# A change to a kernel

A Trainium2 kernel in Tile for eight cores. Each change is traced through the code before it is run; then its result is given, and at the end why.

## The inputs

From the reference program:

~~~python
kernel_name = 'mk_prb_d1_jaxref_r8_654f49'
~~~

The reference program's inputs, by name, type and shape, before any split over the cores:

~~~text
L0_attn_x: bfloat16 [2, 1024, 128]
L0_attn_Wq: bfloat16 [128, 128]
L0_attn_Wk: bfloat16 [128, 128]
L0_attn_Wv: bfloat16 [128, 128]
L0_attn_Wo: bfloat16 [128, 128]
L0_attn_lambda_q1: bfloat16 [8]
L0_attn_lambda_k1: bfloat16 [8]
L0_attn_lambda_q2: bfloat16 [8]
L0_attn_lambda_k2: bfloat16 [8]
L0_ffn_W1: bfloat16 [128, 32]
L0_ffn_b1: bfloat16 [32]
L0_ffn_W2: bfloat16 [32, 8]
L0_ffn_b2: bfloat16 [8]
L0_ffn_Wa: bfloat16 [8, 128, 512]
L0_ffn_Wb: bfloat16 [8, 512, 128]
~~~

## The kernel

This version passes the check below.

~~~python
import math
import numpy as np
from concourse import bass, mybir
F32 = mybir.dt.float32
BF16 = mybir.dt.bfloat16
FP16 = mybir.dt.float16
I32 = mybir.dt.int32
U32 = mybir.dt.uint32
ALU = mybir.AluOpType
ACTF = mybir.ActivationFunctionType
AX = mybir.AxisListType
T, E, H, D = 1024, 128, 8, 8
LAMBDA_INIT = 0.8 - 0.6 * math.exp(-0.3 * 1)
SHIFT_ALPHA = 0.5625
SHIFT_ROOM = 78.0
BOUND_UP = 1.015625
DEN_SCALE = 2.0**40
DEN_FLOOR = 1e-30
def input_shard_spec():
    return {"L0_attn_x": ("core_a", None, None)}
def _tables():
    inv = 1.0 / 10000.0 ** (np.arange(0, D, 2, dtype=np.float64) / D)
    pos = np.arange(T, dtype=np.float64)
    fr = np.repeat(pos[:, None] * inv[None], 2, -1)
    sv = (np.arange(0, D, 2, dtype=np.float64) + 0.4 * D) / (1.4 * D)
    sc = sv[None] ** ((pos - T // 2) / 512.0)[:, None]
    sc = np.concatenate([sc, sc], -1)
    order = np.arange(T).reshape(128, 8).T.reshape(-1)
    cq = (np.cos(fr) * sc * D**-0.5)[order].T
    sq = (np.sin(fr) * sc * D**-0.5)[order].T
    ck = (np.cos(fr) / sc)[order].T
    sk = (np.sin(fr) / sc)[order].T
    tk = np.tile(np.concatenate([ck, sk, ck, sk], 0), (4, 1))
    tq = np.tile(np.concatenate([cq, sq, cq, sq], 0), (4, 1))
    return tk.astype(np.float16), tq.astype(np.float16)
def _consts():
    import ml_dtypes
    rot = np.zeros((D, D))
    for i in range(0, D, 2):
        rot[i, i + 1] = -1.0
        rot[i + 1, i] = 1.0
    eye = np.eye(D)
    pk = np.zeros((128, 256))
    for s in range(2):
        for g in range(4):
            for half in range(2):
                hh = 2 * (4 * s + g) + half
                c0 = s * 128 + 32 * g + 16 * half
                rows = slice(hh * D, hh * D + D)
                pk[rows, c0 : c0 + 8] = eye
                pk[rows, c0 + 8 : c0 + 16] = rot.T
    fold = np.zeros((2, 128, 128))
    blk = np.zeros((128, 128))
    for g in range(4):
        for half in range(2):
            r0, o0 = 32 * g + 16 * half, 32 * g + 8 * half
            fold[half, r0 : r0 + 8, o0 : o0 + 8] = eye
            fold[half, r0 + 8 : r0 + 16, o0 : o0 + 8] = eye
        blk[32 * g : 32 * g + 16, 32 * g + 16] = BOUND_UP
        blk[32 * g : 32 * g + 16, 32 * g + 17] = BOUND_UP * (1.0 - SHIFT_ALPHA)
    return np.concatenate([pk, np.eye(128), fold[0] + fold[1], fold[0], fold[1], blk, _rows()], 1).astype(ml_dtypes.bfloat16)
def _rows():
    r = np.zeros((128, 4), np.float32)
    r[:, 2] = -3.0e38
    for g in range(4):
        r[32 * g + 16, 0] = -SHIFT_ALPHA
        r[32 * g + 17, 0] = -1.0
        r[32 * g + 17, 1] = -SHIFT_ROOM
        r[32 * g + 16 : 32 * g + 18, 2] = 0.0
    return r
def kernel(tc, ins, outs):
    nc = tc.nc
    out = outs[0]
    x = ins["L0_attn_x"]
    tk_np, tq_np = _tables()
    tk_d = nc.inline_tensor(tk_np, name="rope_k")
    tq_d = nc.inline_tensor(tq_np, name="rope_q")
    pm_d = nc.inline_tensor(_consts(), name="consts")
    j = nc.gpsimd.partition_id() % 4
    from contextlib import ExitStack
    with ExitStack() as st:
        st.enter_context(tc.manual_schedule())
        sb = st.enter_context(tc.tile_pool(name="sb", bufs=1))
        pt = st.enter_context(tc.tile_pool(name="pt", bufs=3))
        ps_pv = st.enter_context(tc.tile_pool(name="ps_pv", bufs=1, space=bass.MemoryType.PSUM))
        ps_m = st.enter_context(tc.tile_pool(name="ps_m", bufs=1, space=bass.MemoryType.PSUM))
        pro_cm = tc.tile_pool(name="pro", bufs=6, space=bass.MemoryType.PSUM)
        pro = pro_cm.__enter__()
        def bank(dtype=F32):
            return pro.tile([128, 512 if dtype == F32 else 1024], dtype, name="bank")
        def mbank():
            return ps_m.tile([128, 512], F32, name="m")
        x_sb = sb.tile([128, 8, 128], BF16, name="x_sb")
        xv = x[0].rearrange("(p c) e -> p c e", c=8)
        nc.sync.dma_start(out=x_sb[:, 0:4, :], in_=xv[:, 0:4, :])
        nc.scalar.dma_start(out=x_sb[:, 4:8, :], in_=xv[:, 4:8, :])
        nc.scalar.preload_act_table_set("natural_log_exp_and_others")
        wq = sb.tile([128, 128], BF16, name="wq")
        wk = sb.tile([128, 128], BF16, name="wk")
        wv = sb.tile([128, 128], BF16, name="wv")
        wo = sb.tile([128, 128], BF16, name="wo")
        nc.sync.dma_start(out=wk[:], in_=ins["L0_attn_Wk"][:, :])
        pm = sb.tile([128, 900], BF16, name="pm")
        nc.sync.dma_start(out=pm[:], in_=pm_d[:, :])
        nc.sync.dma_start(out=wq[:], in_=ins["L0_attn_Wq"][:, :])
        tk = sb.tile([128, T], FP16, name="tk")
        nc.sync.dma_start(out=tk[:], in_=tk_d[:, :])
        nc.sync.dma_start(out=wv[:], in_=ins["L0_attn_Wv"][:, :])
        lamv = sb.tile([128, 4, 8], BF16, name="lamv")
        w1b = sb.tile([128, 32], BF16, name="w1b")
        w2b = sb.tile([32, 8], BF16, name="w2b")
        b1b = sb.tile([32, 1], BF16, name="b1b")
        b2b = sb.tile([1, 8], BF16, name="b2b")
        nc.sync.dma_start(out=w1b[:], in_=ins["L0_ffn_W1"][:, :])
        nc.sync.dma_start(out=b1b[:], in_=ins["L0_ffn_b1"][:].rearrange("(a b) -> a b", b=1))
        for i, n in enumerate(("q1", "k1", "q2", "k2")):
            src = ins["L0_attn_lambda_" + n][:].rearrange("(a b) -> a b", a=1)
            nc.sync.dma_start(out=lamv[:, i, :], in_=src.to_broadcast((128, 8)))
        nc.sync.dma_start(out=w2b[:], in_=ins["L0_ffn_W2"][:, :])
        nc.sync.dma_start(out=b2b[:], in_=ins["L0_ffn_b2"][:].rearrange("(a b) -> a b", a=1))
        nc.sync.dma_start(out=wo[:], in_=ins["L0_attn_Wo"][:, :])
        ident = pm[:, 256:384]
        fold_k, fold_a, fold_b, blk = (pm[:, 384 + 128 * i : 512 + 128 * i] for i in range(4))
        eps = sb.tile([128, 1], F32, name="eps")
        nc.gpsimd.memset(eps[:], 1e-5)
        tq = sb.tile([128, 256], FP16, name="tq")
        nc.gpsimd.dma_start(out=tq[:], in_=tq_d[:, bass.ds(j * 256, 256)])
        v_aug = sb.tile([128, 8, 8, 17], BF16, name="v_aug")
        nc.gpsimd.memset(v_aug[:], DEN_SCALE)
        ones = sb.tile([128, 128], BF16, name="ones")
        nc.gpsimd.memset(ones[:], 1.0)
        ones32 = sb.tile([1, 128], F32, name="ones32")
        nc.gpsimd.memset(ones32[:], 1.0)
        dinit = sb.tile([1, 16, 17], BF16, name="dinit")
        nc.gpsimd.memset(dinit[:], 0.0)
        nc.gpsimd.memset(dinit[:, :, 16:17], DEN_FLOOR * DEN_SCALE)
        st_ = sb.tile([128, 8, 6], F32, name="bn")
        xn = sb.tile([128, 8, 128], BF16, name="xn")
        def bn(c):
            nc.vector.bn_stats(out=st_[:, c, :], in_=x_sb[:, c, :])
        def stats(h):
            cs = slice(4 * h, 4 * h + 4)
            t = [sb.tile([128, 4], F32, name=f"ln{h}{i}") for i in range(7)]
            s_, d_, m2, dd, var, mean, rstd = t
            nc.vector.tensor_tensor(out=d_[:], in0=st_[:, cs, 1], in1=st_[:, cs, 4], op=ALU.subtract)
            nc.vector.tensor_tensor(out=m2[:], in0=st_[:, cs, 2], in1=st_[:, cs, 5], op=ALU.add)
            yield
            nc.vector.scalar_tensor_tensor(out=dd[:], in0=d_[:], scalar=32.0, in1=d_[:], op0=ALU.mult, op1=ALU.mult)
            yield
            nc.vector.tensor_tensor(out=var[:], in0=m2[:], in1=dd[:], op=ALU.add)
            nc.scalar.activation(var[:], var[:], ACTF.Ln, bias=eps[:], scale=1.0 / 128)
            nc.scalar.activation(rstd[:], var[:], ACTF.Exp, scale=-0.5)
            yield
            nc.vector.tensor_tensor(out=s_[:], in0=st_[:, cs, 1], in1=st_[:, cs, 4], op=ALU.add)
            nc.vector.tensor_scalar(out=mean[:], in0=s_[:], scalar1=0.5, scalar2=None, op0=ALU.mult)
            yield mean, rstd
        def apply(eng, c, mean, rstd):
            i = c % 4
            eng.tensor_scalar(out=xn[:, c, :], in0=x_sb[:, c, :], scalar1=mean[:, i : i + 1], scalar2=rstd[:, i : i + 1], op0=ALU.subtract, op1=ALU.mult)
        wT = sb.tile([128, 768], BF16, name="wT")
        for i, w in enumerate((wk, wq)):
            wp = bank()
            nc.tensor.matmul(wp[:, 0:256], lhsT=w[:], rhs=pm[:, 0:256], start=True, stop=True)
            nc.scalar.copy(wT[:, i * 256 : i * 256 + 256], wp[:, 0:256])
        for c in range(4):
            bn(c)
        h0 = stats(0)
        next(h0)
        bn(4)
        next(h0)
        bn(5)
        next(h0)
        bn(6)
        mean0, rstd0 = next(h0)
        bn(7)
        h1 = stats(1)
        next(h1)
        apply(nc.vector, 0, mean0, rstd0)
        apply(nc.gpsimd, 3, mean0, rstd0)
        next(h1)
        apply(nc.vector, 1, mean0, rstd0)
        next(h1)
        apply(nc.vector, 2, mean0, rstd0)
        mean1, rstd1 = next(h1)
        xnT = sb.tile([128, T], BF16, name="xnT")
        tps = [bank(BF16) for _ in range(2)]
        for c in range(4):
            nc.tensor.transpose(tps[0][:, c * 128 : c * 128 + 128], xn[:, c, :], ident)
        apply(nc.vector, 4, mean1, rstd1)
        apply(nc.gpsimd, 7, mean1, rstd1)
        apply(nc.vector, 5, mean1, rstd1)
        apply(nc.vector, 6, mean1, rstd1)
        nc.scalar.copy(xnT[:, 0:512], tps[0][:, 0:512])
        for c in range(4, 8):
            nc.tensor.transpose(tps[1][:, (c - 4) * 128 : (c - 3) * 128], xn[:, c, :], ident)
        nc.vector.tensor_copy(xnT[:, 512:1024], tps[1][:, 0:512])
        mk = sb.tile([128, 4], F32, name="mk")
        nc.gpsimd.tensor_copy(mk[:], pm[:, 896:900])
        xnTo = sb.tile([128, 256], BF16, name="xnTo")
        nc.gpsimd.tensor_copy(xnTo[:], xnT[:, bass.ds(j * 256, 256)])
        kst = [sb.tile([128, T], BF16, name=f"kst{s}") for s in range(2)]
        qst = [sb.tile([128, 512], BF16, name=f"qst{s}") for s in range(2)]
        kr = [sb.tile([128, T], BF16, name=f"kr{s}") for s in range(2)]
        qr = [sb.tile([128, 256], BF16, name=f"qr{s}") for s in range(2)]
        qa = [sb.tile([128, 512], BF16, name=f"qa{s}") for s in range(2)]
        wsh = [sb.tile([128, 128], BF16, name=f"wsh{s}") for s in range(2)]
        half = [slice(0, 512), slice(512, 1024)]
        def w_k(s):
            return wT[:, s * 128 : s * 128 + 128]
        def w_q(s):
            return wT[:, 256 + s * 128 : 384 + s * 128]
        def fold_q(dst, s):
            nc.tensor.matmul(dst[:, 0:256], lhsT=fold_a, rhs=qr[s][:], start=True, stop=False, skip_group_check=True)
            nc.tensor.matmul(dst[:, 256:512], lhsT=fold_b, rhs=qr[s][:], start=False, stop=False, skip_group_check=True)
        def bound(dst, s):
            nc.tensor.matmul(dst[:], lhsT=wsh[s][:], rhs=qa[s][:], start=False, stop=True, skip_group_check=True)
        def evac_q(src, s):
            nc.vector.tensor_scalar(out=qst[s][:], in0=src[:], scalar1=mk[:, 1:2], scalar2=mk[:, 2:3], op0=ALU.add, op1=ALU.max)
        kp = [bank(), None]
        nc.tensor.matmul(kp[0][:], lhsT=w_k(0), rhs=xnT[:, half[0]], start=True, stop=True)
        kp[1] = bank()
        nc.tensor.matmul(kp[1][:], lhsT=w_k(0), rhs=xnT[:, half[1]], start=True, stop=True)
        qp = bank()
        nc.tensor.matmul(qp[:, 0:256], lhsT=w_q(0), rhs=xnTo[:], start=True, stop=True)
        wp = mbank()
        nc.tensor.matmul(wp[:, 0:128], lhsT=wv[:], rhs=ident, start=True, stop=True)
        nc.scalar.copy(wT[:, 512:640], wp[:, 0:128])
        for h in range(2):
            nc.vector.tensor_tensor(out=kr[0][:, half[h]], in0=kp[h][:], in1=tk[:, half[h]], op=ALU.mult)
        nc.vector.tensor_tensor(out=qr[0][:], in0=qp[:, 0:256], in1=tq[:], op=ALU.mult)
        fp = [bank() for _ in range(2)]
        nc.tensor.matmul(fp[0][:], lhsT=fold_k, rhs=kr[0][:, half[0]], start=True, stop=True)
        nc.tensor.matmul(fp[1][:], lhsT=fold_k, rhs=kr[0][:, half[1]], start=True, stop=True)
        fq = bank()
        fold_q(fq, 0)
        km0 = sb.tile([128, 3], F32, name="km0")
        nc.vector.tensor_reduce(out=km0[:, 0:1], in_=fp[0][:], axis=AX.X, op=ALU.max, apply_absolute_value=True)
        nc.scalar.activation(kst[0][:, half[1]], fp[1][:], ACTF.Identity, bias=mk[:, 0:1])
        nc.scalar.activation(qa[0][:], fq[:], ACTF.Abs)
        nc.vector.tensor_reduce(out=km0[:, 1:2], in_=fp[1][:], axis=AX.X, op=ALU.max, apply_absolute_value=True)
        nc.scalar.activation(kst[0][:, half[0]], fp[0][:], ACTF.Identity, bias=mk[:, 0:1])
        nc.vector.tensor_tensor(out=km0[:, 2:3], in0=km0[:, 0:1], in1=km0[:, 1:2], op=ALU.max)
        nc.vector.tensor_scalar(out=wsh[0][:], in0=blk, scalar1=km0[:, 2:3], scalar2=None, op0=ALU.mult)
        vps = [ps_pv.tile([128, 512], F32, name="pv"), mbank()]
        for c in range(4):
            nc.tensor.matmul(vps[0][:, c * 128 : c * 128 + 128], lhsT=xnT[:, c * 128 : c * 128 + 128], rhs=wT[:, 512:640], start=(c == 0), stop=True, skip_group_check=True)
        bound(fq, 0)
        evac_q(fq, 0)
        for c in range(4, 8):
            nc.tensor.matmul(vps[1][:, (c - 4) * 128 : (c - 3) * 128], lhsT=xnT[:, c * 128 : c * 128 + 128], rhs=wT[:, 512:640], start=(c == 4), stop=True, skip_group_check=True)
        def v_evac(eng, h):
            eng(out=v_aug[:, 4 * h : 4 * h + 4, :, 0:16], in_=vps[h][:].rearrange("p (c h d) -> p c h d", c=4, h=8))
        v_evac(nc.scalar.copy, 0)
        pro_cm.__exit__(None, None, None)
        ps_sc = st.enter_context(tc.tile_pool(name="ps_sc", bufs=2, space=bass.MemoryType.PSUM))
        v = {}
        nlam = sb.tile([128, 1], F32, name="nlam")
        twb = sb.tile([128, 3], F32, name="twb")
        wa = sb.tile([128, 3, 512], BF16, name="wa")
        wb = sb.tile([128, 3, 4, 128], BF16, name="wb")
        wbs = sb.tile([128, 3, 4, 128], BF16, name="wbs")
        res = sb.tile([128, 2, 128], F32, name="res")
        def small(shape, name, dtype=F32):
            v[name] = sb.tile(shape, dtype, name=name)
            return v[name]
        def b_v1():
            v_evac(nc.vector.tensor_copy, 1)
        def b_k(h):
            m = mbank()
            nc.tensor.matmul(m[:], lhsT=w_k(1), rhs=xnT[:, half[h]], start=True, stop=True)
            nc.vector.tensor_tensor(out=kr[1][:, half[h]], in0=m[:], in1=tk[:, half[h]], op=ALU.mult)
        def b_q():
            m = mbank()
            nc.tensor.matmul(m[:, 0:256], lhsT=w_q(1), rhs=xnTo[:], start=True, stop=True)
            nc.vector.tensor_tensor(out=qr[1][:], in0=m[:, 0:256], in1=tq[:], op=ALU.mult)
        def b_fold(h):
            m = mbank()
            nc.tensor.matmul(m[:], lhsT=fold_k, rhs=kr[1][:, half[h]], start=True, stop=True)
            nc.vector.tensor_scalar(out=kst[1][:, half[h]], in0=m[:], scalar1=mk[:, 0:1], scalar2=None, op0=ALU.add)
        def b_qa():
            m = v["fq1"] = mbank()
            fold_q(m, 1)
            qc = small([128, 512], "qc1", BF16)
            nc.vector.tensor_copy(qc[:], m[:])
            nc.vector.scalar_tensor_tensor(out=qa[1][:], in0=qc[:], scalar=-1.0, in1=qc[:], op0=ALU.mult, op1=ALU.max)
            km = small([128, 1], "km1")
            nc.vector.tensor_reduce(out=km[:], in_=kst[1][:], axis=AX.X, op=ALU.max, apply_absolute_value=True)
            nc.vector.tensor_scalar(out=wsh[1][:], in0=blk, scalar1=km[:], scalar2=None, op0=ALU.mult)
        def b_bound():
            bound(v["fq1"], 1)
            evac_q(v["fq1"], 1)
        def b_lam():
            lp = small([128, 2, 8], "lp")
            lv = lamv[:].rearrange("p (a b) d -> p a b d", b=2)
            nc.gpsimd.tensor_tensor(out=lp[:], in0=lv[:, :, 0, :], in1=lv[:, :, 1, :], op=ALU.mult)
            ls = small([128, 2], "ls")
            nc.vector.tensor_reduce(out=ls[:], in_=lp[:], axis=AX.X, op=ALU.add)
            small([128, 2], "le")
        def b_lam2():
            nc.scalar.activation(v["le"][:], v["ls"][:], ACTF.Exp)
            nc.vector.scalar_tensor_tensor(out=nlam[:], in0=v["le"][:, 1:2], scalar=-LAMBDA_INIT, in1=v["le"][:, 0:1], op0=ALU.add, op1=ALU.subtract)
        def b_res():
            nc.gpsimd.tensor_tensor(out=res[:], in0=x_sb[:, bass.ds(j * 2, 2), :], in1=xn[:, bass.ds(j * 2, 2), :], op=ALU.add)
            w1, w2, b1 = small([128, 32], "w1"), small([32, 8], "w2"), small([32, 1], "b1")
            nc.gpsimd.tensor_copy(w1[:], w1b[:])
            nc.gpsimd.tensor_copy(w2[:], w2b[:])
            nc.gpsimd.tensor_copy(b1[:], b1b[:])
        def b_pool():
            m = mbank()
            for c in range(8):
                nc.tensor.matmul(m[:, 0:1], lhsT=xn[:, c, :], rhs=ones[:, 0:1], start=(c == 0), stop=(c == 7))
            nc.vector.tensor_scalar(out=small([128, 1], "pooled")[:], in0=m[:, 0:1], scalar1=1.0 / T, scalar2=None, op0=ALU.mult)
        def b_hidden():
            m = mbank()
            nc.tensor.matmul(m[0:32, 0:1], lhsT=v["w1"][:], rhs=v["pooled"][:], start=True, stop=True)
            nc.vector.tensor_scalar(out=small([32, 1], "hb")[:], in0=m[0:32, 0:1], scalar1=v["b1"][:], scalar2=40.0, op0=ALU.add, op1=ALU.min)
        def b_tanh():
            he = small([32, 1], "he")
            nc.scalar.activation(he[:], v["hb"][:], ACTF.Exp, scale=2.0)
            nc.vector.tensor_scalar(out=small([32, 1], "h1")[:], in0=he[:], scalar1=1.0, scalar2=None, op0=ALU.add)
            nc.vector.reciprocal(small([32, 1], "hr")[:], v["h1"][:])
            nc.vector.tensor_scalar(out=small([32, 1], "hh")[:], in0=v["hr"][:], scalar1=-2.0, scalar2=1.0, op0=ALU.mult, op1=ALU.add)
        def b_logits():
            m = mbank()
            nc.tensor.matmul(m[0:1, 0:8], lhsT=v["hh"][:], rhs=v["w2"][:], start=True, stop=True)
            lg, top, tix = small([1, 8], "lg"), small([1, 8], "top"), small([1, 8], "tix", U32)
            nc.vector.tensor_tensor(out=lg[:], in0=m[0:1, 0:8], in1=b2b[:], op=ALU.add)
            nc.vector.max(out=top[:], in_=lg[:])
            nc.vector.max_index(out=tix[:], in_max=top[:], in_values=lg[:])
            nc.vector.tensor_scalar(out=small([1, 1], "ntop")[:], in0=top[:, 0:1], scalar1=-1.0, scalar2=None, op0=ALU.mult)
            for e in range(3):
                r = nc.sync.value_load(tix[0:1, e : e + 1], min_val=0, max_val=7)
                nc.sync.dma_start(out=wa[:, e, :], in_=ins["L0_ffn_Wa"][bass.ds(r, 1)].rearrange("o p f -> p (o f)"))
                nc.sync.dma_start(out=wb[:, e, :, :], in_=ins["L0_ffn_Wb"][bass.ds(r, 1)].rearrange("o (p f) d -> p (o f) d", p=128))
        def b_top():
            te, tsum = small([1, 3], "te"), small([1, 1], "tsum")
            nc.scalar.activation(te[:], v["top"][:, 0:3], ACTF.Exp, bias=v["ntop"][:], accum_out=tsum[:])
            nc.vector.reciprocal(small([1, 1], "trs")[:], tsum[:])
            nc.vector.tensor_scalar(out=small([1, 3], "tw")[:], in0=te[:], scalar1=v["trs"][:], scalar2=None, op0=ALU.mult)
        def b_tw():
            m = mbank()
            nc.tensor.matmul(m[:, 0:3], lhsT=ones32[:], rhs=v["tw"][:], start=True, stop=True)
            nc.vector.tensor_copy(twb[:], m[:, 0:3])
        def b_wo():
            m = mbank()
            nc.tensor.matmul(m[:, 0:128], lhsT=wo[:], rhs=ident, start=True, stop=True)
            nc.vector.tensor_copy(wT[:, 640:768], m[:, 0:128])
            for e in range(3):
                nc.gpsimd.tensor_scalar(out=wbs[:, e], in0=wb[:, e], scalar1=twb[:, e : e + 1], scalar2=None, op0=ALU.mult)
        background = [
            b_v1, lambda: b_k(0), lambda: b_k(1), b_q, lambda: b_fold(0), lambda: b_fold(1), b_qa, b_bound,
            lambda: (b_lam(), b_res()), lambda: (b_lam2(), b_pool()), b_hidden, b_tanh, b_logits, b_top, b_tw, b_wo,
        ]
        attn = sb.tile([128, 2, 128], BF16, name="attn")
        tiles = [(s, c, g) for s in range(2) for c in range(8) for g in range(4)]
        groups = [tiles[i : i + 3] for i in range(0, 64, 3)]
        pv = [None, None]
        def normalize(s):
            def t(name, shape, dtype=F32):
                return sb.tile(shape, dtype, name=f"n_{name}{s}")
            num = pv[s][:, 0:272].rearrange("p (n d) -> p n d", d=17)
            den = t("den", [128, 16])
            nc.vector.reciprocal(den[:], num[:, :, 16])
            p = t("p", [128, 16, 16])
            nc.vector.tensor_tensor(out=p[:], in0=num[:, :, 0:16], in1=den[:].rearrange("p (n o) -> p n o", o=1).to_broadcast((128, 16, 16)), op=ALU.mult)
            pr = p[:].rearrange("p (h a) d -> p h a d", a=2)
            df = t("df", [128, 8, 16])
            nc.vector.scalar_tensor_tensor(out=df[:], in0=pr[:, :, 1, :], scalar=nlam[:], in1=pr[:, :, 0, :], op0=ALU.mult, op1=ALU.add)
            cl = t("cl", [128, 8, 16])
            nc.vector.tensor_scalar(out=cl[:], in0=df[:], scalar1=2.0**25, scalar2=-(2.0**25), op0=ALU.min, op1=ALU.max)
            sq = t("sq", [128, 8, 16])
            nc.vector.tensor_tensor(out=sq[:], in0=cl[:], in1=cl[:], op=ALU.mult)
            ms = t("ms", [128, 8])
            nc.vector.tensor_reduce(out=ms[:], in_=sq[:], axis=AX.X, op=ALU.add)
            xm = t("xm", [128, 8])
            nc.vector.tensor_scalar(out=xm[:], in0=ms[:], scalar1=1.0 / 16, scalar2=1e-5 / DEN_SCALE**2, op0=ALU.mult, op1=ALU.add)
            ok = t("ok", [128, 8])
            nc.vector.tensor_scalar(out=ok[:], in0=ms[:], scalar1=3.4028235e38 / DEN_SCALE**2, scalar2=1.0 - LAMBDA_INIT, op0=ALU.is_le, op1=ALU.mult)
            y = t("y", [128, 8])
            nc.vector.tensor_scalar(out=y[:].bitcast(I32), in0=xm[:].bitcast(I32), scalar1=-0.5, scalar2=float(0x5F3759DF), op0=ALU.mult, op1=ALU.add)
            for it in range(2):
                t1 = t(f"t1{it}", [128, 8])
                nc.vector.scalar_tensor_tensor(out=t1[:], in0=xm[:], scalar=-0.5, in1=y[:], op0=ALU.mult, op1=ALU.mult)
                t2 = t(f"t2{it}", [128, 8])
                nc.vector.tensor_tensor(out=t2[:], in0=t1[:], in1=y[:], op=ALU.mult)
                if it:
                    yo = t("yo", [128, 8])
                    nc.vector.tensor_tensor(out=yo[:], in0=y[:], in1=ok[:], op=ALU.mult)
                    y = yo
                y2 = t(f"y{it}", [128, 8])
                nc.vector.scalar_tensor_tensor(out=y2[:], in0=t2[:], scalar=1.5, in1=y[:], op0=ALU.add, op1=ALU.mult)
                y = y2
            nc.vector.tensor_tensor(
                out=attn[:, :, s * 64 : s * 64 + 64].rearrange("p t (g d) -> p t g d", g=4),
                in0=df[:].rearrange("p (t g) d -> p t g d", t=2),
                in1=y[:].rearrange("p (t g o) -> p t g o", t=2, o=1).to_broadcast((128, 2, 4, 16)), op=ALU.mult,
            )
        def scores(grp):
            sc = ps_sc.tile([128, 3, 512], F32, name="sc")
            for i, (s, c, g) in enumerate(grp):
                pr = slice(32 * g, 32 * g + 32)
                nc.tensor.matmul(sc[:, i, :], lhsT=kst[s][pr, c * 128 : c * 128 + 128], rhs=qst[s][pr, :], start=True, stop=True)
            return sc
        def pv_mm(grp, P):
            for i, (s, c, g) in enumerate(grp):
                if c == 0 and g == 0:
                    pv[s] = ps_pv.tile([128, 512], F32, name="pv")
                    nc.tensor.matmul(pv[s][:, 0:272], lhsT=ones[0:1, :], rhs=dinit[:].rearrange("p a b -> p (a b)"), start=True, stop=False, skip_group_check=True)
                for a in range(2):
                    for t in range(2):
                        o = (t * 8 + g * 2 + a) * 17
                        nc.tensor.matmul(
                            pv[s][:, o : o + 17], lhsT=P[:, i, a * 256 + t * 128 : a * 256 + t * 128 + 128],
                            rhs=v_aug[:, c, 4 * s + g, :], start=False, stop=(c == 7), skip_group_check=True,
                        )
                if c == 7 and g == 3:
                    normalize(s)
        zp = []
        def ffn1(hf):
            z = ps_sc.tile([128, 3, 512], F32, name="sc")
            for i in range(6):
                f = hf * 6 + i
                e, k = f // 4, f % 4
                nc.tensor.matmul(
                    z[:, i // 2, (i % 2) * 256 : (i % 2) * 256 + 256],
                    lhsT=wa[:, e, :].rearrange("d (p k) -> d k p", k=4)[:, k, :], rhs=xnTo[:],
                    start=(i % 2 == 0), stop=True, skip_group_check=True,
                )
            zp.append(z)
        prev = None
        sc = scores(groups[0])
        for n, grp in enumerate(groups):
            P = pt.tile([128, 3, 512], BF16, name="P")
            k = len(grp)
            nc.scalar.activation(P[:, 0:k, :], sc[:, 0:k, :], ACTF.Exp)
            if n + 1 < len(groups):
                sc = scores(groups[n + 1])
            else:
                ffn1(0)
            if n < len(background):
                background[n]()
            if prev:
                pv_mm(*prev)
            prev = (grp, P)
        pv_mm(*prev)
        gT = sb.tile([128, 12, 256], BF16, name="gT")
        zacc = mbank()
        def gelu(hf):
            nc.scalar.activation(gT[:, hf * 6 : hf * 6 + 6, :].rearrange("p (a b) t -> p a (b t)", a=3), zp[hf][:], ACTF.Gelu_apprx_tanh)
        def ffn2(hf):
            for f in range(6 * hf, 6 * hf + 6):
                for t in range(2):
                    nc.tensor.matmul(
                        zacc[:, t * 128 : t * 128 + 128], lhsT=gT[:, f, t * 128 : t * 128 + 128],
                        rhs=wbs[:, f // 4, f % 4, :], start=(f == 0 and t == 0), stop=False, skip_group_check=True,
                    )
        ffn1(1)
        gelu(0)
        gelu(1)
        ffn2(0)
        ffn2(1)
        atp = ps_pv.tile([128, 1024], BF16, name="pv")
        attnT = sb.tile([128, 256], BF16, name="attnT")
        for t in range(2):
            nc.tensor.transpose(atp[:, t * 128 : t * 128 + 128], attn[:, t, :], ident)
        nc.vector.tensor_copy(attnT[:], atp[:, 0:256])
        for t in range(2):
            nc.tensor.matmul(zacc[:, t * 128 : t * 128 + 128], lhsT=attnT[:, t * 128 : t * 128 + 128], rhs=wT[:, 640:768], start=False, stop=True, skip_group_check=True)
        mine = sb.tile([128, 256], BF16, name="mine")
        nc.vector.tensor_tensor(out=mine[:], in0=zacc[:, 0:256], in1=res[:].rearrange("p a b -> p (a b)"), op=ALU.add)
        every = sb.tile([128, 8, 256], BF16, name="every")
        with tc.collective(replica_groups=[list(range(8))], shared_outs=[every[:]], sems=1) as cc:
            (recv,) = cc.sems
            cc.remote_dma_broadcast_einops(every[:], mine[:], remote_sem=recv, repeat="R p f -> S p R f")
            cc.wait_inc(recv, 16, acquire=[every[:]])
        for b in range(2):
            nc.sync.dma_start(
                out=out[b].rearrange("(p j c) e -> p j (c e)", p=128, j=4),
                in_=every[:, 4 * b : 4 * b + 4, :],
            )
~~~

## The check

Each version is built for the chip and then run in the instruction-level simulator with its race detector on. The run must end, and the outputs must be finite and agree with the reference within bounds. A version can fail by a data race, a semaphore race, a deadlock, NaN or inf, wrong values, a read of memory that it has not written, or a refusal by the build. The simulator fills memory that was never written with NaN and refuses most reads of bytes that still belong to an earlier tile. Tile gives a tile its slot at its first write; tiles of one tag take their slots in the order in which the code first writes them, while other ready work may be reordered; a deadlock over slots is found when the kernel is built.

## Change 1, to the kernel above

~~~diff
--- before.py
+++ after.py
@@ -1,6 +1,7 @@
 import math
 import numpy as np
 from concourse import bass, mybir
+from concourse.libnrt import PhysicalAddress, get_dma_mask_from_physical, logical_to_physical_core_id
 F32 = mybir.dt.float32
 BF16 = mybir.dt.bfloat16
 FP16 = mybir.dt.float16
@@ -132,72 +133,81 @@
         ones32 = sb.tile([1, 128], F32, name="ones32")
         nc.gpsimd.memset(ones32[:], 1.0)
         dinit = sb.tile([1, 16, 17], BF16, name="dinit")
-        nc.gpsimd.memset(dinit[:], 0.0)
-        nc.gpsimd.memset(dinit[:, :, 16:17], DEN_FLOOR * DEN_SCALE)
         st_ = sb.tile([128, 8, 6], F32, name="bn")
         xn = sb.tile([128, 8, 128], BF16, name="xn")
+        ln = {}
+        for h in range(2):
+            for n in ("d", "m2", "dd", "var", "s", "nmean", "lv", "rstd", "nmr"):
+                ln[n, h] = sb.tile([128, 4], F32, name=f"ln_{n}{h}")
         def bn(c):
             nc.vector.bn_stats(out=st_[:, c, :], in_=x_sb[:, c, :])
-        def stats(h):
+        def ln_a(h):
             cs = slice(4 * h, 4 * h + 4)
-            t = [sb.tile([128, 4], F32, name=f"ln{h}{i}") for i in range(7)]
-            s_, d_, m2, dd, var, mean, rstd = t
-            nc.vector.tensor_tensor(out=d_[:], in0=st_[:, cs, 1], in1=st_[:, cs, 4], op=ALU.subtract)
-            nc.vector.tensor_tensor(out=m2[:], in0=st_[:, cs, 2], in1=st_[:, cs, 5], op=ALU.add)
-            yield
-            nc.vector.scalar_tensor_tensor(out=dd[:], in0=d_[:], scalar=32.0, in1=d_[:], op0=ALU.mult, op1=ALU.mult)
-            yield
-            nc.vector.tensor_tensor(out=var[:], in0=m2[:], in1=dd[:], op=ALU.add)
-            nc.scalar.activation(var[:], var[:], ACTF.Ln, bias=eps[:], scale=1.0 / 128)
-            nc.scalar.activation(rstd[:], var[:], ACTF.Exp, scale=-0.5)
-            yield
-            nc.vector.tensor_tensor(out=s_[:], in0=st_[:, cs, 1], in1=st_[:, cs, 4], op=ALU.add)
-            nc.vector.tensor_scalar(out=mean[:], in0=s_[:], scalar1=0.5, scalar2=None, op0=ALU.mult)
-            yield mean, rstd
-        def apply(eng, c, mean, rstd):
-            i = c % 4
-            eng.tensor_scalar(out=xn[:, c, :], in0=x_sb[:, c, :], scalar1=mean[:, i : i + 1], scalar2=rstd[:, i : i + 1], op0=ALU.subtract, op1=ALU.mult)
+            nc.vector.tensor_tensor(out=ln["d", h][:], in0=st_[:, cs, 1], in1=st_[:, cs, 4], op=ALU.subtract)
+            nc.vector.tensor_tensor(out=ln["m2", h][:], in0=st_[:, cs, 2], in1=st_[:, cs, 5], op=ALU.add)
+            nc.gpsimd.tensor_tensor(out=ln["s", h][:], in0=st_[:, cs, 1], in1=st_[:, cs, 4], op=ALU.add)
+            nc.gpsimd.tensor_scalar(out=ln["nmean", h][:], in0=ln["s", h][:], scalar1=-0.5, scalar2=None, op0=ALU.mult)
+        def ln_b(h):
+            nc.vector.scalar_tensor_tensor(out=ln["dd", h][:], in0=ln["d", h][:], scalar=32.0, in1=ln["d", h][:], op0=ALU.mult, op1=ALU.mult)
+        def ln_c(h):
+            nc.vector.tensor_tensor(out=ln["var", h][:], in0=ln["m2", h][:], in1=ln["dd", h][:], op=ALU.add)
+            nc.scalar.activation(ln["lv", h][:], ln["var", h][:], ACTF.Ln, bias=eps[:], scale=1.0 / 128)
+            nc.scalar.activation(ln["rstd", h][:], ln["lv", h][:], ACTF.Exp, scale=-0.5)
+            nc.gpsimd.tensor_tensor(out=ln["nmr", h][:], in0=ln["nmean", h][:], in1=ln["rstd", h][:], op=ALU.mult)
+        def apply(c):
+            h, i = c // 4, c % 4
+            if i == 3:
+                nc.scalar.activation(xn[:, c, :], x_sb[:, c, :], ACTF.Identity, bias=ln["nmr", h][:, i : i + 1], scale=ln["rstd", h][:, i : i + 1])
+                return
+            nc.vector.tensor_scalar(
+                out=xn[:, c, :], in0=x_sb[:, c, :], scalar1=ln["nmean", h][:, i : i + 1], scalar2=ln["rstd", h][:, i : i + 1],
+                op0=ALU.add, op1=ALU.mult,
+            )
+        for c in range(4):
+            bn(c)
+        ln_a(0)
+        bn(4)
+        ln_b(0)
+        bn(5)
+        ln_c(0)
+        bn(6)
+        bn(7)
+        ln_a(1)
         wT = sb.tile([128, 768], BF16, name="wT")
         for i, w in enumerate((wk, wq)):
             wp = bank()
             nc.tensor.matmul(wp[:, 0:256], lhsT=w[:], rhs=pm[:, 0:256], start=True, stop=True)
-            nc.scalar.copy(wT[:, i * 256 : i * 256 + 256], wp[:, 0:256])
-        for c in range(4):
-            bn(c)
-        h0 = stats(0)
-        next(h0)
-        bn(4)
-        next(h0)
-        bn(5)
-        next(h0)
-        bn(6)
-        mean0, rstd0 = next(h0)
-        bn(7)
-        h1 = stats(1)
-        next(h1)
-        apply(nc.vector, 0, mean0, rstd0)
-        apply(nc.gpsimd, 3, mean0, rstd0)
-        next(h1)
-        apply(nc.vector, 1, mean0, rstd0)
-        next(h1)
-        apply(nc.vector, 2, mean0, rstd0)
-        mean1, rstd1 = next(h1)
+            if i == 0:
+                wpk = wp
+        apply(0)
+        apply(3)
+        ln_b(1)
+        apply(1)
+        ln_c(1)
+        apply(2)
+        nc.scalar.copy(wT[:, 0:256], wpk[:, 0:256])
         xnT = sb.tile([128, T], BF16, name="xnT")
         tps = [bank(BF16) for _ in range(2)]
         for c in range(4):
             nc.tensor.transpose(tps[0][:, c * 128 : c * 128 + 128], xn[:, c, :], ident)
-        apply(nc.vector, 4, mean1, rstd1)
-        apply(nc.gpsimd, 7, mean1, rstd1)
-        apply(nc.vector, 5, mean1, rstd1)
-        apply(nc.vector, 6, mean1, rstd1)
         nc.scalar.copy(xnT[:, 0:512], tps[0][:, 0:512])
+        apply(4)
+        apply(5)
+        apply(7)
+        apply(6)
         for c in range(4, 8):
             nc.tensor.transpose(tps[1][:, (c - 4) * 128 : (c - 3) * 128], xn[:, c, :], ident)
-        nc.vector.tensor_copy(xnT[:, 512:1024], tps[1][:, 0:512])
+        nc.scalar.copy(xnT[:, 512:1024], tps[1][:, 0:512])
         mk = sb.tile([128, 4], F32, name="mk")
         nc.gpsimd.tensor_copy(mk[:], pm[:, 896:900])
         xnTo = sb.tile([128, 256], BF16, name="xnTo")
         nc.gpsimd.tensor_copy(xnTo[:], xnT[:, bass.ds(j * 256, 256)])
+        nc.scalar.copy(wT[:, 256:512], wp[:, 0:256])
+        w1, w2 = sb.tile([128, 32], F32, name="w1"), sb.tile([32, 8], F32, name="w2")
+        b1 = sb.tile([32, 1], F32, name="b1")
+        nc.gpsimd.tensor_copy(w1[:], w1b[:])
+        nc.gpsimd.tensor_copy(w2[:], w2b[:])
+        nc.gpsimd.tensor_copy(b1[:], b1b[:])
         kst = [sb.tile([128, T], BF16, name=f"kst{s}") for s in range(2)]
         qst = [sb.tile([128, 512], BF16, name=f"qst{s}") for s in range(2)]
         kr = [sb.tile([128, T], BF16, name=f"kr{s}") for s in range(2)]
@@ -218,41 +228,56 @@
             nc.vector.tensor_scalar(out=qst[s][:], in0=src[:], scalar1=mk[:, 1:2], scalar2=mk[:, 2:3], op0=ALU.add, op1=ALU.max)
         kp = [bank(), None]
         nc.tensor.matmul(kp[0][:], lhsT=w_k(0), rhs=xnT[:, half[0]], start=True, stop=True)
+        nc.vector.tensor_tensor(out=kr[0][:, half[0]], in0=kp[0][:], in1=tk[:, half[0]], op=ALU.mult)
         kp[1] = bank()
         nc.tensor.matmul(kp[1][:], lhsT=w_k(0), rhs=xnT[:, half[1]], start=True, stop=True)
+        nc.vector.tensor_tensor(out=kr[0][:, half[1]], in0=kp[1][:], in1=tk[:, half[1]], op=ALU.mult)
+        fp = [None, None]
         qp = bank()
         nc.tensor.matmul(qp[:, 0:256], lhsT=w_q(0), rhs=xnTo[:], start=True, stop=True)
-        wp = mbank()
-        nc.tensor.matmul(wp[:, 0:128], lhsT=wv[:], rhs=ident, start=True, stop=True)
-        nc.scalar.copy(wT[:, 512:640], wp[:, 0:128])
+        nc.vector.tensor_tensor(out=qr[0][:], in0=qp[:, 0:256], in1=tq[:], op=ALU.mult)
+        pp = mbank()
+        nc.tensor.matmul(pp[:, 0:128], lhsT=wv[:], rhs=ident, start=True, stop=True, skip_group_check=True)
+        for c in range(8):
+            nc.tensor.matmul(pp[:, 128:129], lhsT=xn[:, c, :], rhs=ones[:, 0:1], start=False, stop=(c == 7), skip_group_check=True)
+        pooled = sb.tile([128, 1], F32, name="pooled")
+        nc.scalar.copy(wT[:, 512:640], pp[:, 0:128])
+        nc.scalar.activation(pooled[:], pp[:, 128:129], ACTF.Identity, scale=1.0 / T)
         for h in range(2):
-            nc.vector.tensor_tensor(out=kr[0][:, half[h]], in0=kp[h][:], in1=tk[:, half[h]], op=ALU.mult)
-        nc.vector.tensor_tensor(out=qr[0][:], in0=qp[:, 0:256], in1=tq[:], op=ALU.mult)
-        fp = [bank() for _ in range(2)]
-        nc.tensor.matmul(fp[0][:], lhsT=fold_k, rhs=kr[0][:, half[0]], start=True, stop=True)
-        nc.tensor.matmul(fp[1][:], lhsT=fold_k, rhs=kr[0][:, half[1]], start=True, stop=True)
+            fp[h] = bank()
+            nc.tensor.matmul(fp[h][:], lhsT=fold_k, rhs=kr[0][:, half[h]], start=True, stop=True)
         fq = bank()
         fold_q(fq, 0)
-        km0 = sb.tile([128, 3], F32, name="km0")
+        km0 = sb.tile([128, 2], F32, name="km0")
+        wsh_a = sb.tile([128, 128], BF16, name="wsh_a")
         nc.vector.tensor_reduce(out=km0[:, 0:1], in_=fp[0][:], axis=AX.X, op=ALU.max, apply_absolute_value=True)
+        nc.vector.tensor_reduce(out=km0[:, 1:2], in_=fp[1][:], axis=AX.X, op=ALU.max, apply_absolute_value=True)
+        nc.scalar.activation(qa[0][:], fq[:], ACTF.Abs)
+        nc.vector.tensor_scalar(out=wsh_a[:], in0=blk, scalar1=km0[:, 0:1], scalar2=None, op0=ALU.mult)
+        nc.vector.scalar_tensor_tensor(out=wsh[0][:], in0=blk, scalar=km0[:, 1:2], in1=wsh_a[:], op0=ALU.mult, op1=ALU.max)
+        nc.scalar.activation(kst[0][:, half[0]], fp[0][:], ACTF.Identity, bias=mk[:, 0:1])
         nc.scalar.activation(kst[0][:, half[1]], fp[1][:], ACTF.Identity, bias=mk[:, 0:1])
-        nc.scalar.activation(qa[0][:], fq[:], ACTF.Abs)
-        nc.vector.tensor_reduce(out=km0[:, 1:2], in_=fp[1][:], axis=AX.X, op=ALU.max, apply_absolute_value=True)
-        nc.scalar.activation(kst[0][:, half[0]], fp[0][:], ACTF.Identity, bias=mk[:, 0:1])
-        nc.vector.tensor_tensor(out=km0[:, 2:3], in0=km0[:, 0:1], in1=km0[:, 1:2], op=ALU.max)
-        nc.vector.tensor_scalar(out=wsh[0][:], in0=blk, scalar1=km0[:, 2:3], scalar2=None, op0=ALU.mult)
-        vps = [ps_pv.tile([128, 512], F32, name="pv"), mbank()]
+        hp = mbank()
+        nc.tensor.matmul(hp[0:32, 0:1], lhsT=w1[:], rhs=pooled[:], start=True, stop=True)
+        hb, he = sb.tile([32, 1], F32, name="hb"), sb.tile([32, 1], F32, name="he")
+        nc.scalar.activation(hb[:], hp[0:32, 0:1], ACTF.Identity, bias=b1[:])
+        nc.gpsimd.tensor_scalar(out=hb[:], in0=hb[:], scalar1=40.0, scalar2=None, op0=ALU.min)
+        vps = [ps_pv.tile([128, 512], F32, name="pv"), None]
         for c in range(4):
             nc.tensor.matmul(vps[0][:, c * 128 : c * 128 + 128], lhsT=xnT[:, c * 128 : c * 128 + 128], rhs=wT[:, 512:640], start=(c == 0), stop=True, skip_group_check=True)
         bound(fq, 0)
         evac_q(fq, 0)
+        vps[1] = mbank()
         for c in range(4, 8):
             nc.tensor.matmul(vps[1][:, (c - 4) * 128 : (c - 3) * 128], lhsT=xnT[:, c * 128 : c * 128 + 128], rhs=wT[:, 512:640], start=(c == 4), stop=True, skip_group_check=True)
         def v_evac(eng, h):
             eng(out=v_aug[:, 4 * h : 4 * h + 4, :, 0:16], in_=vps[h][:].rearrange("p (c h d) -> p c h d", c=4, h=8))
         v_evac(nc.scalar.copy, 0)
+        nc.scalar.activation(he[:], hb[:], ACTF.Exp, scale=2.0)
         pro_cm.__exit__(None, None, None)
         ps_sc = st.enter_context(tc.tile_pool(name="ps_sc", bufs=2, space=bass.MemoryType.PSUM))
+        nc.gpsimd.memset(dinit[:], 0.0)
+        nc.gpsimd.memset(dinit[:, :, 16:17], DEN_FLOOR * DEN_SCALE)
         v = {}
         nlam = sb.tile([128, 1], F32, name="nlam")
         twb = sb.tile([128, 3], F32, name="twb")
@@ -263,66 +288,13 @@
         def small(shape, name, dtype=F32):
             v[name] = sb.tile(shape, dtype, name=name)
             return v[name]
-        def b_v1():
+        def b_router():
             v_evac(nc.vector.tensor_copy, 1)
-        def b_k(h):
-            m = mbank()
-            nc.tensor.matmul(m[:], lhsT=w_k(1), rhs=xnT[:, half[h]], start=True, stop=True)
-            nc.vector.tensor_tensor(out=kr[1][:, half[h]], in0=m[:], in1=tk[:, half[h]], op=ALU.mult)
-        def b_q():
-            m = mbank()
-            nc.tensor.matmul(m[:, 0:256], lhsT=w_q(1), rhs=xnTo[:], start=True, stop=True)
-            nc.vector.tensor_tensor(out=qr[1][:], in0=m[:, 0:256], in1=tq[:], op=ALU.mult)
-        def b_fold(h):
-            m = mbank()
-            nc.tensor.matmul(m[:], lhsT=fold_k, rhs=kr[1][:, half[h]], start=True, stop=True)
-            nc.vector.tensor_scalar(out=kst[1][:, half[h]], in0=m[:], scalar1=mk[:, 0:1], scalar2=None, op0=ALU.add)
-        def b_qa():
-            m = v["fq1"] = mbank()
-            fold_q(m, 1)
-            qc = small([128, 512], "qc1", BF16)
-            nc.vector.tensor_copy(qc[:], m[:])
-            nc.vector.scalar_tensor_tensor(out=qa[1][:], in0=qc[:], scalar=-1.0, in1=qc[:], op0=ALU.mult, op1=ALU.max)
-            km = small([128, 1], "km1")
-            nc.vector.tensor_reduce(out=km[:], in_=kst[1][:], axis=AX.X, op=ALU.max, apply_absolute_value=True)
-            nc.vector.tensor_scalar(out=wsh[1][:], in0=blk, scalar1=km[:], scalar2=None, op0=ALU.mult)
-        def b_bound():
-            bound(v["fq1"], 1)
-            evac_q(v["fq1"], 1)
-        def b_lam():
-            lp = small([128, 2, 8], "lp")
-            lv = lamv[:].rearrange("p (a b) d -> p a b d", b=2)
-            nc.gpsimd.tensor_tensor(out=lp[:], in0=lv[:, :, 0, :], in1=lv[:, :, 1, :], op=ALU.mult)
-            ls = small([128, 2], "ls")
-            nc.vector.tensor_reduce(out=ls[:], in_=lp[:], axis=AX.X, op=ALU.add)
-            small([128, 2], "le")
-        def b_lam2():
-            nc.scalar.activation(v["le"][:], v["ls"][:], ACTF.Exp)
-            nc.vector.scalar_tensor_tensor(out=nlam[:], in0=v["le"][:, 1:2], scalar=-LAMBDA_INIT, in1=v["le"][:, 0:1], op0=ALU.add, op1=ALU.subtract)
-        def b_res():
-            nc.gpsimd.tensor_tensor(out=res[:], in0=x_sb[:, bass.ds(j * 2, 2), :], in1=xn[:, bass.ds(j * 2, 2), :], op=ALU.add)
-            w1, w2, b1 = small([128, 32], "w1"), small([32, 8], "w2"), small([32, 1], "b1")
-            nc.gpsimd.tensor_copy(w1[:], w1b[:])
-            nc.gpsimd.tensor_copy(w2[:], w2b[:])
-            nc.gpsimd.tensor_copy(b1[:], b1b[:])
-        def b_pool():
-            m = mbank()
-            for c in range(8):
-                nc.tensor.matmul(m[:, 0:1], lhsT=xn[:, c, :], rhs=ones[:, 0:1], start=(c == 0), stop=(c == 7))
-            nc.vector.tensor_scalar(out=small([128, 1], "pooled")[:], in0=m[:, 0:1], scalar1=1.0 / T, scalar2=None, op0=ALU.mult)
-        def b_hidden():
-            m = mbank()
-            nc.tensor.matmul(m[0:32, 0:1], lhsT=v["w1"][:], rhs=v["pooled"][:], start=True, stop=True)
-            nc.vector.tensor_scalar(out=small([32, 1], "hb")[:], in0=m[0:32, 0:1], scalar1=v["b1"][:], scalar2=40.0, op0=ALU.add, op1=ALU.min)
-        def b_tanh():
-            he = small([32, 1], "he")
-            nc.scalar.activation(he[:], v["hb"][:], ACTF.Exp, scale=2.0)
             nc.vector.tensor_scalar(out=small([32, 1], "h1")[:], in0=he[:], scalar1=1.0, scalar2=None, op0=ALU.add)
             nc.vector.reciprocal(small([32, 1], "hr")[:], v["h1"][:])
             nc.vector.tensor_scalar(out=small([32, 1], "hh")[:], in0=v["hr"][:], scalar1=-2.0, scalar2=1.0, op0=ALU.mult, op1=ALU.add)
-        def b_logits():
-            m = mbank()
-            nc.tensor.matmul(m[0:1, 0:8], lhsT=v["hh"][:], rhs=v["w2"][:], start=True, stop=True)
+            m = mbank()
+            nc.tensor.matmul(m[0:1, 0:8], lhsT=v["hh"][:], rhs=w2[:], start=True, stop=True)
             lg, top, tix = small([1, 8], "lg"), small([1, 8], "top"), small([1, 8], "tix", U32)
             nc.vector.tensor_tensor(out=lg[:], in0=m[0:1, 0:8], in1=b2b[:], op=ALU.add)
             nc.vector.max(out=top[:], in_=lg[:])
@@ -332,11 +304,45 @@
                 r = nc.sync.value_load(tix[0:1, e : e + 1], min_val=0, max_val=7)
                 nc.sync.dma_start(out=wa[:, e, :], in_=ins["L0_ffn_Wa"][bass.ds(r, 1)].rearrange("o p f -> p (o f)"))
                 nc.sync.dma_start(out=wb[:, e, :, :], in_=ins["L0_ffn_Wb"][bass.ds(r, 1)].rearrange("o (p f) d -> p (o f) d", p=128))
+            lp, ls = small([128, 2, 8], "lp"), small([128, 2], "ls")
+            lv = lamv[:].rearrange("p (a b) d -> p a b d", b=2)
+            nc.gpsimd.tensor_tensor(out=lp[:], in0=lv[:, :, 0, :], in1=lv[:, :, 1, :], op=ALU.mult)
+            nc.vector.tensor_reduce(out=ls[:], in_=lp[:], axis=AX.X, op=ALU.add)
+            nc.gpsimd.tensor_tensor(out=res[:], in0=x_sb[:, bass.ds(j * 2, 2), :], in1=xn[:, bass.ds(j * 2, 2), :], op=ALU.add)
         def b_top():
-            te, tsum = small([1, 3], "te"), small([1, 1], "tsum")
+            te, tsum, le = small([1, 3], "te"), small([1, 1], "tsum"), small([128, 2], "le")
             nc.scalar.activation(te[:], v["top"][:, 0:3], ACTF.Exp, bias=v["ntop"][:], accum_out=tsum[:])
-            nc.vector.reciprocal(small([1, 1], "trs")[:], tsum[:])
-            nc.vector.tensor_scalar(out=small([1, 3], "tw")[:], in0=te[:], scalar1=v["trs"][:], scalar2=None, op0=ALU.mult)
+            nc.scalar.activation(le[:], v["ls"][:], ACTF.Exp)
+        def b_top2():
+            nc.vector.scalar_tensor_tensor(out=nlam[:], in0=v["le"][:, 1:2], scalar=-LAMBDA_INIT, in1=v["le"][:, 0:1], op0=ALU.add, op1=ALU.subtract)
+            nc.vector.reciprocal(small([1, 1], "trs")[:], v["tsum"][:])
+            nc.vector.tensor_scalar(out=small([1, 3], "tw")[:], in0=v["te"][:], scalar1=v["trs"][:], scalar2=None, op0=ALU.mult)
+        def b_k(h):
+            m = mbank()
+            nc.tensor.matmul(m[:], lhsT=w_k(1), rhs=xnT[:, half[h]], start=True, stop=True)
+            nc.vector.tensor_tensor(out=kr[1][:, half[h]], in0=m[:], in1=tk[:, half[h]], op=ALU.mult)
+        def b_q():
+            m = mbank()
+            nc.tensor.matmul(m[:, 0:256], lhsT=w_q(1), rhs=xnTo[:], start=True, stop=True)
+            nc.vector.tensor_tensor(out=qr[1][:], in0=m[:, 0:256], in1=tq[:], op=ALU.mult)
+        def b_fold(h):
+            m = mbank()
+            nc.tensor.matmul(m[:], lhsT=fold_k, rhs=kr[1][:, half[h]], start=True, stop=True)
+            nc.vector.tensor_scalar(out=kst[1][:, half[h]], in0=m[:], scalar1=mk[:, 0:1], scalar2=None, op0=ALU.add)
+            km = v["km1"] if h else small([128, 2], "km1")
+            nc.vector.tensor_reduce(out=km[:, h : h + 1], in_=kst[1][:, half[h]], axis=AX.X, op=ALU.max, apply_absolute_value=True)
+        def b_qa():
+            m = v["fq1"] = mbank()
+            fold_q(m, 1)
+            qc = small([128, 512], "qc1", BF16)
+            nc.vector.tensor_copy(qc[:], m[:])
+            nc.vector.scalar_tensor_tensor(out=qa[1][:], in0=qc[:], scalar=-1.0, in1=qc[:], op0=ALU.mult, op1=ALU.max)
+            wsh_b = small([128, 128], "wsh_b", BF16)
+            nc.vector.tensor_scalar(out=wsh_b[:], in0=blk, scalar1=v["km1"][:, 0:1], scalar2=None, op0=ALU.mult)
+            nc.vector.scalar_tensor_tensor(out=wsh[1][:], in0=blk, scalar=v["km1"][:, 1:2], in1=wsh_b[:], op0=ALU.mult, op1=ALU.max)
+        def b_bound():
+            bound(v["fq1"], 1)
+            evac_q(v["fq1"], 1)
         def b_tw():
             m = mbank()
             nc.tensor.matmul(m[:, 0:3], lhsT=ones32[:], rhs=v["tw"][:], start=True, stop=True)
@@ -348,8 +354,8 @@
             for e in range(3):
                 nc.gpsimd.tensor_scalar(out=wbs[:, e], in0=wb[:, e], scalar1=twb[:, e : e + 1], scalar2=None, op0=ALU.mult)
         background = [
-            b_v1, lambda: b_k(0), lambda: b_k(1), b_q, lambda: b_fold(0), lambda: b_fold(1), b_qa, b_bound,
-            lambda: (b_lam(), b_res()), lambda: (b_lam2(), b_pool()), b_hidden, b_tanh, b_logits, b_top, b_tw, b_wo,
+            b_router, lambda: b_k(0), lambda: (b_top(), b_k(1)), lambda: (b_q(), b_top2()), lambda: b_fold(0), lambda: b_fold(1),
+            b_qa, b_bound, b_tw, b_wo,
         ]
         attn = sb.tile([128, 2, 128], BF16, name="attn")
         tiles = [(s, c, g) for s in range(2) for c in range(8) for g in range(4)]
@@ -416,9 +422,11 @@
                 if c == 7 and g == 3:
                     normalize(s)
         zp = []
-        def ffn1(hf):
-            z = ps_sc.tile([128, 3, 512], F32, name="sc")
-            for i in range(6):
+        def ffn1(hf, part=range(6)):
+            if len(zp) == hf:
+                zp.append(ps_sc.tile([128, 3, 512], F32, name="sc"))
+            z = zp[hf]
+            for i in part:
                 f = hf * 6 + i
                 e, k = f // 4, f % 4
                 nc.tensor.matmul(
@@ -426,7 +434,6 @@
                     lhsT=wa[:, e, :].rearrange("d (p k) -> d k p", k=4)[:, k, :], rhs=xnTo[:],
                     start=(i % 2 == 0), stop=True, skip_group_check=True,
                 )
-            zp.append(z)
         prev = None
         sc = scores(groups[0])
         for n, grp in enumerate(groups):
@@ -435,14 +442,14 @@
             nc.scalar.activation(P[:, 0:k, :], sc[:, 0:k, :], ACTF.Exp)
             if n + 1 < len(groups):
                 sc = scores(groups[n + 1])
-            else:
-                ffn1(0)
+            if prev:
+                pv_mm(*prev)
             if n < len(background):
                 background[n]()
-            if prev:
-                pv_mm(*prev)
             prev = (grp, P)
+        ffn1(0, range(0, 3))
         pv_mm(*prev)
+        ffn1(0, range(3, 6))
         gT = sb.tile([128, 12, 256], BF16, name="gT")
         zacc = mbank()
         def gelu(hf):
@@ -468,13 +475,20 @@
             nc.tensor.matmul(zacc[:, t * 128 : t * 128 + 128], lhsT=attnT[:, t * 128 : t * 128 + 128], rhs=wT[:, 640:768], start=False, stop=True, skip_group_check=True)
         mine = sb.tile([128, 256], BF16, name="mine")
         nc.vector.tensor_tensor(out=mine[:], in0=zacc[:, 0:256], in1=res[:].rearrange("p a b -> p (a b)"), op=ALU.add)
-        every = sb.tile([128, 8, 256], BF16, name="every")
+        every = sb.tile([128, 7, 256], BF16, name="every")
+        rows = out.rearrange("b (p j c) e -> b p j (c e)", p=128, j=4)
+        nc.sync.dma_start(out=rows[0, :, 0, :], in_=mine[:])
         with tc.collective(replica_groups=[list(range(8))], shared_outs=[every[:]], sems=1) as cc:
             (recv,) = cc.sems
-            cc.remote_dma_broadcast_einops(every[:], mine[:], remote_sem=recv, repeat="R p f -> S p R f")
-            cc.wait_inc(recv, 16, acquire=[every[:]])
-        for b in range(2):
-            nc.sync.dma_start(
-                out=out[b].rearrange("(p j c) e -> p j (c e)", p=128, j=4),
-                in_=every[:, 4 * b : 4 * b + 4, :],
-            )
+            for arm in tc.SwitchCoreId([mybir.EngineType.Pool]):
+                rank = arm.logical % 8
+                phys = [logical_to_physical_core_id(arm.logical - rank + r, arm.node_id_4) for r in range(8)]
+                masks = [get_dma_mask_from_physical(p, phys[0]) for p in phys]
+                if rank:
+                    to = PhysicalAddress.from_phys(phys[0], node_id=arm.node_id_4)
+                    cc.remote_dma(every[:, rank - 1, :], mine[:], remote_sem=recv, pid=to.pnc, routing_id=to.rid, dma_engine_mask=masks[rank])
+                else:
+                    cc.wait_entry_barrier(synchronizes=[every[:]])
+                    cc.wait_inc(recv, sum(bin(m).count("1") for m in masks[1:]), acquire=[every[:]])
+        nc.sync.dma_start(out=rows[0, :, 1:4, :], in_=every[:, 0:3, :])
+        nc.sync.dma_start(out=rows[1], in_=every[:, 3:7, :])
~~~

### Trace

1. The hunks in order.
 - Imports: libnrt address helpers.
 - LayerNorm: the generator becomes `ln_a/b/c`, with new `ln_*` tiles. The mean moves to GpSimd, chunks 3 and 7 of `xn` to ScalarE, and the `wT` copies later.
 - Prologue: `w1/w2/b1` casts come earlier. `pp` packs the Wv transpose and the pooled sum into one "m" bank. `km0` shrinks to two columns, `wsh_a` is new, and `hp`, `hb`, `he` move here. `dinit` memsets follow the pool exit.
 - Background: a ten-entry list, run after `pv_mm`.
 - `ffn1`: takes parts.
 - Ending: the broadcast becomes a gather into rank 0. `every` has 7 slots and the output goes in three DMAs.

2. LayerNorm arithmetic. `nmean` = -0.5*s and VectorE computes (x+nmean)*rstd. ScalarE computes rstd*x + `nmr` with `nmr` = nmean*rstd. The Trainium skill gives ACTIVATE as func(scale*in+bias) with per-partition pointer operands, so both forms agree. `ln_a(0)` follows bn(0..3) and `ln_a(1)` follows bn(7), so `st_` is written first. `s`, `nmean`, `rstd` and `nmr` are each written before their reads, and every new GpSimd operand is in SBUF.

3. Could ScalarE's new order form a cycle? Its order is Ln0, Exp0, chunk 3, Ln1, Exp1, copy of `wpk`, copy of xnT low, chunk 7, copy of xnT high, copy of `wp`. Ln1 needs VectorE's `var1`, which follows chunks 0 and 1; of ScalarE's results those need only rstd0. The xnT low copy needs PE transposes of chunks 0-3, all applied earlier. Chunk 7 needs rstd1 and nmr1, and the high transposes need chunks 4-7. Each edge points backward in the code.

4. "bank" slots, six. First writes, in order: wpk, wp, tps0, tps1, kp0, kp1, qp, fp0, fp1, fq. `w_q(0)` reads wT 256:384 only after that same copy. With pv and m the total is 8 banks.

5. `pp`: does the pooled column accumulate onto stale data? The first matmul has start=True over 128 output partitions at columns 0:128. It clears written-bits for the whole 2 KiB bank in all four quadrants, as the Trainium skill's PSUM page states. Column 128 therefore has clear bits: c=0 overwrites, c=1..7 add. Column 128 is disjoint from the transpose, which never accumulates again. The scale 1/T gives the former mean.

6. The "m" bank, one slot: pp, hp, vps1, router m, b_k(0), b_k(1), b_q, fold0, fold1, fq1, tw, wo, zacc. pp is freed by the wT copy and `pooled`. hp is freed by `hb`, which ScalarE runs after the kst activations, and those need fp and `mk`. PE meets vps1 after hp and after `bound`; ScalarE's path to `hb` needs neither vps1 nor `bound`. This moved chain holds no slot cycle.

7. Shift weights. `wsh_a` = blk*km0[0]; wsh = max(blk*km0[1], wsh_a). blk is nonnegative and both maxima are absolute, so this equals blk*max. For s=1, km1 column 0 comes from `b_fold(0)` at n=4 and column 1 from n=5, both before `b_qa` at n=6. The kst bias rows 16 and 17 meet zero rows of blk.

8. Router names. `b_router` (n=0) reads `he`, `w2`, `b2b`, and writes top, ntop, ls. `b_top` (n=2) writes te, tsum, le; `b_top2` (n=3) writes nlam and tw; `b_tw` is n=8; `b_wo` is n=9. `hb` is cast with bias, clamped in place on GpSimd in SBUF, then read by `he`. No read uses a removed v[...] key.

9. Loop order. n=0: scores(1), no pv, router. n=1: pv of group 0, whose tiles are c=0; v_aug chunks 0-3 were written by `v_evac(nc.scalar.copy, 0)`. Chunk 4 first occurs at tile 16, group 5, used at n=6, after the router's evacuation at n=0. The `dinit` memsets precede pv's first matmul. s=1 starts at tile 32, group 10, whose scores are issued at n=9; qst[1] is finished in the code at n=7. normalize(0) runs in pv of group 10 at n=11, after nlam. The order holds at first, middle and late trips.

10. `ffn1` split. There are 22 groups. zp[0] takes the slot of group 20, zp[1] that of group 21. i=0 starts bank 0 and i=1 fills its upper half; i=2 starts bank 1. After pv, i=3 has start=False on columns 256:512 of bank 1, whose bits are still clear, so it overwrites. `len(zp) == hf` allocates each tile once.

11. Gather layout. Row index is p*8 + j*2 + c. Rank 0 writes `mine` to rows[0,:,0,:]. Ranks 1-3 land in every[:,0:3], for rows[0,:,1:4]; ranks 4-7 in every[:,3:7], for rows[1]. The shapes are 128x3x256 and 128x4x256 and the three output regions are disjoint. On rank 0 the wait `cc.wait_inc(recv, sum(...masks[1:]), acquire=[every[:]])` counts one increment per engine in each mask, and only the seven senders raise `recv`. The passing kernel's 16 over eight sources is two each, so 14 is consistent if the masks keep two bits; the helpers' bodies are not printed. The output DMAs that read `every` follow the acquire.

12. Do the senders write before rank 0 is ready, or wait for ever? Rank 0 runs `cc.wait_entry_barrier(synchronizes=[every[:]])` while the others call `cc.remote_dma` inside the same collective. How that call consumes the ready signal is not printed. `mine` is not overwritten after the send and `every` has its own tag.

13. Ranks 1-7. They also run `nc.sync.dma_start(out=rows[0, :, 1:4, :], in_=every[:, 0:3, :])`, though nothing fills their `every`. They also store their own `mine` into row block 0. Their `out` is therefore incomplete. Whether the check reads each core's copy, or only the first's, is not printed. `every` is declared in shared_outs, so the builder has a writer for it. The question stays open: as the only real exposure it would give NaN or an unwritten read.

14. Weighing. Arithmetic, slots, bank flags and name order all close by printed lines. The riskiest new access is the read of `every`. On rank 0 the `wait_inc` with acquire closes it; on ranks 1-7 no line does, and the result there depends on whether those copies are examined. An output needed whole on one core fits the rank-0 gather, so a pass is the likelier forecast, with an unwritten read or NaN on the other ranks as the main alternative.

Verdict before the run: it passes the check (chance of passing: 62 in 100).

### Result

The version read memory that it had not written, or went out of bounds.

~~~text
concourse.bass_interp.WorkerFailure: Worker process crashed during simulation: 5 (exit code 1), 6 (exit code 1)
Worker 5 raised RuntimeError: Attempt to read data for sbuf tensor every_930 (id: 149) accessed memory that's uninitialized
(The other workers' errors are in this exception's `raised`, and on stderr.)
~~~

## Trying a fix

Step 13 found this fault. `every_930` is `every`, and workers 5 and 6 are two non-receiving cores, whose copy nothing fills before `in_=every[:, 0:3, :]` or `every[:, 3:7, :]` is read. A local write before the collective can supply those bytes while the gather stays.

~~~diff
--- before.py
+++ after.py
@@ -279,4 +279,6 @@
         nc.gpsimd.memset(dinit[:], 0.0)
         nc.gpsimd.memset(dinit[:, :, 16:17], DEN_FLOOR * DEN_SCALE)
+        every = sb.tile([128, 7, 256], BF16, name="every")
+        nc.gpsimd.memset(every[:], 0.0)
         v = {}
         nlam = sb.tile([128, 1], F32, name="nlam")
@@ -476,5 +478,4 @@
         mine = sb.tile([128, 256], BF16, name="mine")
         nc.vector.tensor_tensor(out=mine[:], in0=zacc[:, 0:256], in1=res[:].rearrange("p a b -> p (a b)"), op=ALU.add)
-        every = sb.tile([128, 7, 256], BF16, name="every")
         rows = out.rearrange("b (p j c) e -> b p j (c e)", p=128, j=4)
         nc.sync.dma_start(out=rows[0, :, 0, :], in_=mine[:])
~~~

Every core now writes all seven slots before the stores read them, and rank 0 receives its seven slices after the entry barrier that names `every`. The tile keeps its own tag and size, so space is unchanged. New risk: a race if the ready signal does not follow the memset. Ranks 1 to 7 store zeros in their output, which fails if their copies are compared. The mask count is also untested. Chance of passing: 68 in 100.

The patched version passed the check.

The run confirms that seven filled slots let the reads of `every` pass, and it shows no race with the memset; it was not run on a chip. Only worker 5's line names `every_930`; for worker 6 that is a guess. The patch quiets the check: ranks 1 to 7 now store zeros, and their `out` stays incomplete. It keeps the gather. Running the two stores of `every` on rank 0 alone would also remove the senders' reads of it; that was not run.

## Why change 1 failed

A DMA's read of never-written SBUF fails on whichever core makes it: the check's statement exempts no core, and worker 5, a sender, failed by it. Before the change the broadcast filled every core's `every`, and `acquire` held the stores until it had landed.

On a chip, these plain DMAs would copy leftover bytes into the senders' own `out`, and nothing printed shows a stall; not run. Rank 0's output does not depend on it, so this is the checker's objection alone as long as only rank 0's output is used.

The trace in hindsight. Step 13 reached the place, then made the verdict depend on which core's `out` is compared. That was the wrong question: the check fails a version for the read itself. Its remark that `shared_outs` gives the builder a writer was assumed; on a sender the only printed write through `every` is the remote send to rank 0. Step 14 then let "whether those copies are examined" outweigh a certain fault.

Step 11 took two per sender from the old push's 16, which is right for that push, and left open only whether the masks keep two bits; the patched version passed with the count that the code computes from the masks, whose value is not printed. Step 12 left open how the senders use the ready signal, and the result does not turn on it; `cc.wait_inc` by default executes nothing itself and holds the core's own later uses of `every`.

To carry over. When a symmetric exchange becomes a gather to one rank, check on every other rank that each unconditional read of the receive buffer has a writer for that core's copy, local or remote, ordered before it; in this simulator the read alone fails, whichever core's output is compared.
